# A change to a kernel

A Trainium2 kernel in raw Bass. Each change is traced through the code before it is run; then its result is given, and at the end why.

## The inputs

From the reference program:

~~~python
kernel_name = 'mk_gnn_preln_d2_gnn_r64_27f813'
~~~

The reference program's inputs, by name, type and shape:

~~~text
x: float32 [256, 1024]
src: int32 [8448]
dst: int32 [8448]
edge_weight: float32 [8448]
L0_gnn_W_hh: float32 [2048, 1024]
L0_gnn_b_hh: float32 [1024]
L0_gnn_W_oo: float32 [2048, 1024]
L0_gnn_b_oo: float32 [1024]
L0_gnn_W_ho: float32 [2048, 1024]
L0_gnn_b_ho: float32 [1024]
L0_gnn_W_a: float32 [1024, 1]
L0_gnn_b_a: float32 [1]
L0_gnn_W_hn: float32 [2048, 1024]
L0_gnn_b_hn: float32 [1024]
L0_gnn_W_on: float32 [2048, 1024]
L0_gnn_b_on: float32 [1024]
L1_gnn_bias: float32 [1024]
~~~

## The kernel

This version passes the check below. Parts that the changes do not touch are left out, as marked.

~~~python
import concourse.bass as bass
from concourse import mybir
from contextlib import ExitStack
P = 128
N = 256
NT = N // P
D = 1024
KC = D // P
HALF = 512
E = 8448
ET = E // P
NH = 64
OO_TILES = 5
BEFORE_OO = 48
HO = list(range(1 + OO_TILES, ET))
OO = list(range(1, 1 + OO_TILES))
LOT = 3
HH_LOT = 6
FEW_LOT = 9
def lots():
    end = len(HO) - LOT
    parts = [HO[i:i + LOT] for i in range(0, BEFORE_OO, LOT)] + [OO[:LOT], OO[LOT:]]
    parts += [HO[i:i + LOT] for i in range(BEFORE_OO, end, LOT)] + [HO[end:end + 2], HO[end + 2:]]
    parts.insert(HH_LOT, [0])
    return parts
LOTS = lots()
NLOTS = len(LOTS)
EARLY = list(range(1 + OO_TILES))
ENTRY = [len(EARLY) + sum(map(len, LOTS[:g])) for g in range(NLOTS + 1)]
COUNTED = EARLY + [t for lot in LOTS for t in lot if t > OO_TILES]
NTH = {t: i for i, t in enumerate(COUNTED)}
LTH = {t: i for i, t in enumerate(t for lot in LOTS for t in lot)}
LAST_OO = [OO[-1] in lot for lot in LOTS].index(True)
GATHERED = [t for lot in LOTS for t in lot if t != 0]
PLACE = {t: i for i, t in enumerate(GATHERED)}
WSLOTS = 5
HALVES = 4
NP = 12
NQ = 8
RING = 9
WRING = 6
LRING = 6
SPLIT = 2 * KC
HH = 2 * KC
PLAIN = 3 * KC
JOBS = 4 * KC
PRE_HEAD = 5
PRE_GQ = 4
PRE_T = 2
PRE = PRE_HEAD + PRE_GQ + PRE_T
TOPS = SPLIT + HH - PRE + PLAIN
CHUNKS = TOPS + 2 * KC
PACE = [2, 1, 2, 1, 2] * 3 + [1, 1, 2, 2, 1]
JOBS_FROM = 3
JOBS_IN = [0] * JOBS_FROM + PACE + [0] * (NLOTS - JOBS_FROM - len(PACE))
LATE_TOP, LAST_TOP = 5, 6
FREED = len(GATHERED) - NP
LAST_SLOT = [(FREED + n) % NP for n in range(2 * (KC - LAST_TOP))]
ROWS_AT = FREED + len(LAST_SLOT)
ROW_SLOT = ROWS_AT % NP
HN_AT = ROWS_AT + NT
HN_IN_GP = 4
HN_SLOT = [(HN_AT + k) % NP for k in range(HN_IN_GP)]
BREP_AT = HN_AT + HN_IN_GP
BREP_SLOT = BREP_AT % NP
BIASES = 5
LOW0 = 32
NEG = -3.0e38
EPS = 1e-5
TAIL = (0, 1)
FREED_Q = len(GATHERED) - NQ
LATE_TILES, LAST_TILES, HN_TILES = 56, 61, 62
assert BREP_AT < len(GATHERED)
assert FREED_Q % NQ + 3 <= NQ
assert ROW_SLOT + NT <= NP
def uses_before(q):
    gone = q - WSLOTS
    if gone < SPLIT:
        return gone + 1
    return gone + PRE + 1 if gone < TOPS else TOPS + PRE + (gone - TOPS) // 2 + 1
def gnn_block(nc, x, edge_ids, edge_w, weights, bias_rows, w_a, b_a, l1_bias, out):
    f32, f32r, bf16, i32 = mybir.dt.float32, mybir.dt.float32r, mybir.dt.bfloat16, mybir.dt.int32
    ALU = mybir.AluOpType
    ACT = mybir.ActivationFunctionType
    AX = mybir.AxisListType
    h_rows = nc.dram_tensor("h_rows", (N, D), f32, kind="Internal").ap()
    p_ho = nc.dram_tensor("p_ho", (N, D), f32, kind="Internal").ap()
    q_ho = nc.dram_tensor("q_ho", (N, D), f32, kind="Internal").ap()
    p_oo = nc.dram_tensor("p_oo", (N, D), f32, kind="Internal").ap()
    q_oo = nc.dram_tensor("q_oo", (N, D), f32, kind="Internal").ap()
    by_tile = lambda t: t.rearrange("(a p) d -> p a d", p=P)
    ctx = ExitStack()
    with ctx:
        sb = lambda name, shape, dt: ctx.enter_context(nc.sbuf_tensor(name, shape, dt))
        pb = lambda name, shape, dt: ctx.enter_context(nc.psum_tensor(name, shape, dt))
        sem = lambda name: ctx.enter_context(nc.semaphore(name))
        def shared(*makes):
            with ExitStack() as part:
                return [part.enter_context(nc.sbuf_tensor(*m)) for m in makes]
        _, hsT = shared(("t_low", [P, 2, NT, D], f32), ("hsT", [P, 2, KC, P], f32))
        x1, AT, Wd, h2, h2T = shared(("x1", [P, NT, D], f32), ("AT", [P, NT, N], f32), ("Wd", [P, NT, N], f32),
                                     ("h2", [P, NT, N], f32), ("h2T", [P, NT, N], f32))
        T = sb("T", [P, 3, NT, D], f32)
        W = sb("W", [P, WSLOTS, D], f32)
        hT = sb("hT", [P, KC, N], f32)
        Wh, Wl, hTh, hTl = shared(("Wh", [P, HALVES, D], f32r), ("Wl", [P, HALVES, D], f32r),
                                  ("hTh", [P, KC, N], f32r), ("hTl", [P, KC, N], f32r))
        _, inv, off, Z, Ex, zT = shared(("gq_low", [P, FREED_Q % NQ, D], f32), ("inv", [P, NT, N], f32),
# ... lines 109 to 111 left out
        RW = sb("RW", [P, WRING, 2, N], f32r)
        _, pre_l = shared(("rl_low", [P, D], f32), ("pre_l", [P, 2, D], f32))
        RL = sb("RL", [P, LRING, 2, N], f32r)
# ... lines 115 to 118 left out
        hn_w = [Gp[:, slot, :] for slot in HN_SLOT]
        hn_w += [W[:, (TOPS + 2 * LAST_TOP + n) % WSLOTS, :] for n in range(KC - HN_IN_GP)]
        rows_h = Gp[:, ROW_SLOT:ROW_SLOT + NT, :]
        brep = Gp[:, BREP_SLOT, :]
        wa = sb("wa", [P, D], f32)
        biases = sb("biases", [LOW0 + 32, D], f32r)
        selr = sb("selr", [LOW0 + 32, BIASES], f32r)
        ids = sb("ids", [P, ET, 2], i32)
        idf = sb("idf", [P, ET, 2], f32)
        ewh = sb("ewh", [P, ET], f32r)
        ewl = sb("ewl", [P, ET], f32r)
        selk = sb("selk", [LOW0 + 32, 3 * NH], f32r)
        sel = sb("sel", [LOW0 + 32, BIASES], f32)
        ident = sb("ident", [P, P], f32)
        iota = sb("iota", [P, N], f32)
        zero = sb("zero", [P, HALF], bf16)
        bar = sb("bar", [P, 1], f32)
        st = sb("st", [P, NT, 2, 6], f32)
        mv = sb("mv", [P, NT, 2], f32)
        sd = sb("sd", [P, NT], f32)
        rs = sb("rs", [P, NT], f32)
        nb = sb("nb", [P, NT], f32)
        epst = sb("epst", [P, 1], f32)
        minus = sb("minus", [P, 1], f32)
        unit = sb("unit", [P, 1], f32)
        warm = sb("warm", [P, 1], f32)
        lg = sb("lg", [P, 2, LOT], f32)
        lgh = sb("lgh", [P, 2, LOT], f32r)
        lgl = sb("lgl", [P, 2, LOT], f32)
        ew = sb("ew", [P, ET], f32)
        brow, = shared(("brow", [LOW0 + 32, D], f32))
        few = sb("few", [P, 2, NT, N], f32)
        pre_f, = shared(("pre_f", [P, 3, D], f32))
        L_few = sb("L_few", [P, 2, NT, N], f32)
        inv_few = sb("inv_few", [P, 2, NT, N], f32)
        off_few = sb("off_few", [P, 2, NT, N], f32)
        mx = sb("mx", [P, 2, NT], f32)
# ... lines 156 to 160 left out
        A = sb("A", [P, NT, N], f32)
        den = sb("den", [P, NT], f32)
        pre = [pre_f[:, n, :] for n in (1, 2, 0)] + [pre_l[:, n, :] for n in range(2)]
        pre += [Gq[:, HALVES + n, :] for n in range(PRE_GQ)] + [T[:, 1, n, :] for n in range(PRE_T)]
        psG = pb("psG", [P, 4, HALF], f32)
        psB = pb("psB", [P, 2, HALF], f32)
        psA = pb("psA", [P, NT, N], f32)
        psW = pb("psW", [P, NT, N], f32)
# ... lines 169 to 177 left out
        s_pre = [sem(f"early_w_in{n}") for n in range(PRE)]
        s_hi, s_lo, s_wused = sem("w_high_made"), sem("w_low_made"), sem("w_used")
# ... lines 180 to 186 left out
        s_v = sem("vector_step")
# ... lines 188 to 202 left out
        s_AT, s_ATc, s_up = sem("AT_made"), sem("AT_copied"), [sem("update_made0"), sem("update_made1")]
        s_Wd, s_st2, s_sd2, s_nb2, s_h2 = sem("Wd_copied"), sem("var2"), sem("std2"), sem("norm2"), sem("h2_made")
# ... lines 205 to 212 left out
        ALL_JOBS = SPLIT + HH + JOBS
        block = ctx.enter_context(nc.Block())
        @block.sync
        def _(sp):
            for t in range(NT):
                sp.dma_start(xs[:, t, :], by_tile(x)[:, t, :]).then_inc(s_x[t], 16)
            def load(q):
                row = (q if q < SPLIT else q + PRE) * P
                sp.dma_start(W[:, q % WSLOTS, :], weights[row:row + P, :]).then_inc(s_w[q % WSLOTS], 16)
            def load_pre(n):
                sp.dma_start(pre[n], weights[(SPLIT + n) * P:(SPLIT + n + 1) * P, :]).then_inc(s_pre[n], 16)
            sp.dma_start(ids[:, :, :], edge_ids).then_inc(s_ids, 16)
            for q in range(WSLOTS):
# ... lines 226 to 231 left out
            for q in range(WSLOTS, TOPS + 2 * LATE_TOP):
                if q - WSLOTS < SPLIT:
                    sp.wait_ge(s_lo, q - WSLOTS + 1)
                else:
                    sp.wait_ge(s_wused, uses_before(q))
                load(q)
                if HALVES < q < SPLIT and q % 2 and q // 2 - 2 < PRE_HEAD:
# ... lines 239 to 242 left out
                elif q == SPLIT + HALVES:
                    for n in range(PRE_HEAD, PRE_HEAD + PRE_GQ):
                        sp.wait_ge(s_wused, min(SPLIT + n - PRE_HEAD - HALVES + 1, SPLIT))
                        load_pre(n)
                if q == 2 * WSLOTS:
                    sp.dma_start(wa[:, :], w_a.broadcast_to((P, D))).then_inc(s_wa, 16)
            def load_top(k):
                for q in range(TOPS + 2 * k, TOPS + 2 * k + 2):
                    sp.wait_ge(s_wused, uses_before(q))
                    load(q)
            def load_last(n):
                sp.wait_ge(s_used, FREED + n + 1)
                row = (TOPS + PRE + 2 * LAST_TOP + n) * P
                sp.dma_start(top_w[n], weights[row:row + P, :]).then_inc(s_top[n], 16)
            def load_hn(k):
                if k < HN_IN_GP:
                    sp.wait_ge(s_used, HN_AT + k + 1)
                else:
                    sp.wait_ge(s_wused, uses_before(TOPS + 2 * LAST_TOP + k - HN_IN_GP))
                sp.dma_start(hn_w[k], weights[(CHUNKS + PRE + k) * P:(CHUNKS + PRE + k + 1) * P, :]
                             ).then_inc(s_hn[k], 16)
# ... lines 264 to 276 left out
            sp.wait_ge(s_tab[2], 16)
            sp.dma_start(x1[:, 1, :], x[P:N, :]).then_inc(s_xlo, 16)
            sp.dma_start(x1[:, 0, 0:HALF], x[0:P, 0:HALF]).then_inc(s_xlo, 16)
            for rows, place_of in ((lower, upper), (upper, lower)):
                sp.dma_start(x1[place_of, 0, HALF:D], x[rows, HALF:D]).then_inc(s_xlo, 16)
            sp.wait_ge(s_ylo, 1)
            sp.dma_start(out[0:P, N:HALF], x1[:, 0, N:HALF]).then_inc(s_out, 16)
            for rows, place_of in ((lower, upper), (upper, lower)):
                sp.dma_start(out[rows, HALF:D], x1[place_of, 0, HALF:D]).then_inc(s_out, 16)
            sp.wait_ge(s_ylo, 2)
            sp.dma_start(out[P:N, N:D], x1[:, 1, N:D]).then_inc(s_out, 16)
            for n, t in enumerate(TAIL):
                sp.wait_ge(s_o, n + 1)
                sp.dma_start(by_tile(out)[:, t, 0:N], x1[:, t, 0:N]).then_inc(s_out, 16)
            sp.wait_ge(s_out, 16 * (2 * NT + 2))
        @block.gpsimd
        def _(pool):
# ... lines 294 to 300 left out
            nc.gpsimd.iota(iota[:, :], pattern=[[1, N]], base=0, channel_multiplier=0,
                           allow_small_or_imprecise_dtypes=True)
            pool.wait_ge(s_pool, 3)
            nc.gpsimd.affine_select(out=ident[:, :], in_=ident[:, :], compare_op=ALU.not_equal, fill=1.0, base=0,
                                    pattern=[[-1, P]], channel_multiplier=1)
            nc.gpsimd.affine_select(out=sel[:, :], in_=sel[:, :], compare_op=ALU.not_equal, fill=1.0, base=0,
                                    pattern=[[-1, BIASES]], channel_multiplier=1).then_inc(s_pool, 1)
            pool.wait_ge(s_pool, 4)
            nc.gpsimd.affine_select(out=sel[:, :], in_=sel[:, :], compare_op=ALU.not_equal, fill=1.0, base=-LOW0,
                                    pattern=[[-1, BIASES]], channel_multiplier=1).then_inc(s_const, 1)
            pool.wait_ge(s_ids, 16)
            nc.gpsimd.tensor_copy(idf[:, :, :], ids[:, :, :]).then_inc(s_idf, 1)
            pool.wait_ge(s_hst, 16)
            for c in range(2):
                nc.gpsimd.indirect_dma_start(out=hs[:, c, :], out_offset=None, in_=h_rows,
                                             in_offset=bass.IndirectOffsetOnAxis(ap=ids[:, 0, c:c + 1], axis=0)
                                             ).then_inc(s_hg[c], 16)
            def p_rows(i):
                if i >= NP:
                    pool.wait_ge(s_used, i - NP + 1)
                elif i == 0:
                    pool.wait_ge(s_tab[0], 32)
                    pool.wait_ge(s_hT, 4)
                elif i == NP - 2:
                    pool.wait_ge(s_hsT, 4)
                t = GATHERED[i]
                if t == 1:
                    pool.wait_ge(s_tab[2], 16)
                nc.gpsimd.indirect_dma_start(out=Gp[:, i % NP, :], out_offset=None, in_=p_oo if t <= OO_TILES else p_ho,
                                             in_offset=bass.IndirectOffsetOnAxis(ap=ids[:, t, 0:1], axis=0)
                                             ).then_inc(s_gp[i % NP], 16)
            def q_rows(i):
                if i >= NQ:
                    pool.wait_ge(s_sum, i - NQ + 1)
                elif i == 0:
                    pool.wait_ge(s_tab[1], 32)
                elif i >= HALVES:
                    pool.wait_ge(s_wused, SPLIT + PRE_HEAD + i - HALVES + 1)
                t = GATHERED[i]
                if t == 1:
                    pool.wait_ge(s_tab[3], 16)
                nc.gpsimd.indirect_dma_start(out=Gq[:, i % NQ, :], out_offset=None, in_=q_oo if t <= OO_TILES else q_ho,
                                             in_offset=bass.IndirectOffsetOnAxis(ap=ids[:, t, 1:2], axis=0)
                                             ).then_inc(s_gq[i % NQ], 16)
            for i in range(NP):
                p_rows(i)
            for i in range(NQ):
                q_rows(i)
            for i in range(NQ, len(GATHERED)):
                q_rows(i)
                if i - NQ + NP < len(GATHERED):
                    p_rows(i - NQ + NP)
        @block.scalar
        def _(act):
            act.wait_ge(s_eps, 1)
            nc.scalar.activation(warm[:, :], epst[:, :], ACT.Sqrt)
            for t in range(NT):
                act.wait_ge(s_var, t + 1)
                nc.scalar.activation(sd[:, t:t + 1], mv[:, t, 1:2], ACT.Sqrt, bias=epst[:, 0:1]).then_inc(s_sd, 1)
                act.wait_ge(s_nb, t + 1)
                nc.scalar.activation(h[:, t, :], xs[:, t, :], ACT.Relu, bias=nb[:, t:t + 1],
# ... lines 362 to 364 left out
            def high(q):
                act.wait_ge(s_w[q % WSLOTS], 16 * (q // WSLOTS + 1))
                if q >= HALVES:
                    act.wait_ge(s_wused, q - HALVES + 1)
                nc.scalar.copy(Wh[:, q % HALVES, :], W[:, q % WSLOTS, :]).then_inc(s_hi, 1)
            def highs(q0, q1):
                for q in range(q0, q1):
                    high(q)
            def evac_even(unit):
                if unit:
                    act.wait_ge(s_tab[0], 32)
                for t in range(NT):
                    if t == 0:
                        act.wait_ge(s_half, unit + 1)
                    else:
                        act.wait_ge(s_wused, (unit + 1) * KC)
                    nc.scalar.copy(T[:, 0, t, 0:HALF], psG[:, 2 * t, :]).then_inc(s_evac, 1)
                    act.wait_ge(s_evac, 2 * unit + t + 1)
                    act.wait_ge(s_evd, 2 * unit + t + 1)
                    act.dma_start(by_tile((p_ho, q_ho)[unit])[:, t, :], T[:, 0, t, :]).then_inc(s_tab[unit], 16)
            def evac(jobs, table):
                act.wait_ge(s_wused, jobs)
                for b in range(2 * NT):
                    nc.scalar.copy(T[:, table, b // 2, b % 2 * HALF:(b % 2 + 1) * HALF], psG[:, b, :]
                                   ).then_inc(s_evac, 1)
            def store(copied, table, dram, stored):
                act.wait_ge(s_evac, copied)
                act.dma_start(by_tile(dram), T[:, table, :, :]).then_inc(stored, 16)
# ... lines 393 to 411 left out
            for r in range(4):
                highs(KC + 4 + r, KC + 5 + r)
                act.wait_ge(s_hsT, r + 1)
                nc.scalar.copy(hsT[:, r // 2, 4 * (r % 2):4 * (r % 2) + 4, :],
                               psB[:, r % 2, :].rearrange("p (k e) -> p k e", e=P)).then_inc(s_hsTc, 1)
            evac_even(1)
            for n, row in enumerate((2, 3, 2)):
                nc.scalar.copy(selk[:, n * NH:(n + 1) * NH], sel[:, row:row + 1].broadcast_to((LOW0 + 32, NH))
                               ).then_inc(s_selk, 1)
            def weight_products(first, tiles):
                for i, t in enumerate(tiles):
                    w = NTH[t]
                    act.wait_ge(s_ohs, first + i + 1)
                    if w >= WRING:
                        act.wait_ge(s_counted, w - WRING + 1)
                    for half, val in enumerate((ewh, ewl)):
                        last = nc.scalar.activation(RW[:, w % WRING, half, :], ohs[:, (first + i) % RING, :].bitcast(f32),
                                                    ACT.Copy, scale=val[:, t:t + 1].bitcast(f32))
                    last.then_inc(s_wprod, 1)
            def logit_product(g, i, half, val):
                n = LTH[LOTS[g][i]]
                if half == 0 and n >= LRING:
                    act.wait_ge(s_placed, n - LRING + 1)
                elif half == 0:
                    act.wait_ge(s_wused, SPLIT + PRE_HEAD)
                return nc.scalar.activation(RL[:, n % LRING, half, :], ohs[:, (ENTRY[g] + i) % RING, :].bitcast(f32),
                                            ACT.Copy, scale=val[:, g % 2, i:i + 1])
            def logit_products(g):
                size, first = len(LOTS[g]), LTH[LOTS[g][0]]
                if LOTS[g][0]:
                    act.wait_ge(s_used, PLACE[LOTS[g][-1]] + 1)
                else:
                    act.wait_ge(s_hh, 1)
                nc.scalar.copy(lgh[:, g % 2, 0:size], lg[:, g % 2, 0:size]).then_inc(s_lgh, 1)
                logit_product(g, 0, 0, lg)
                act.wait_ge(s_lgh, g + 1)
                for i in range(size):
                    nc.scalar.activation(lgl[:, g % 2, i:i + 1], lgh[:, g % 2, i:i + 1].bitcast(f32), ACT.Identity,
                                         bias=lg[:, g % 2, i:i + 1], scale=-1.0).then_inc(s_lgl, 1)
                for i in range(size):
                    if i:
                        logit_product(g, i, 0, lg)
                    act.wait_ge(s_lgl, first + i + 1)
                    logit_product(g, i, 1, lgl).then_inc(s_lprod, 1)
            def guard_counts():
                act.wait_ge(s_counted, ET)
                act.wait_ge(s_sum, FREED_Q + 1)
                nc.scalar.activation(inv[:, :, :], psC, ACT.Relu, bias=minus[:, 0:1]).then_inc(s_cm, 1)
                nc.scalar.activation(off[:, :, :], psC, ACT.Relu, bias=unit[:, 0:1], scale=-1.0).then_inc(s_cm, 1)
                act.wait_ge(s_cm, 2)
                nc.scalar.activation(off[:, :, :], off[:, :, :], ACT.Identity, bias=bar[:, 0:1], scale=NEG).then_inc(s_cm, 1)
            def lot_weights(g):
                if LOTS[g][0] > OO_TILES:
                    weight_products(ENTRY[g], LOTS[g])
# ... lines 466 to 471 left out
            for g in range(NLOTS):
# ... lines 473 to 479 left out
                if g == 1:
                    act.wait_ge(s_wused, SPLIT + HH)
                    for half in range(2):
                        nc.scalar.copy(T[:, 2, 0, half * HALF:(half + 1) * HALF], psG[:, half, :]).then_inc(s_hhc, 1)
                if g == HH_LOT or g == LAST_OO:
                    act.wait_ge(s_placed, LTH[LOTS[g][-1]] + 1)
# ... lines 486 to 502 left out
            for c in range(NT):
# ... lines 504 to 506 left out
                if c == 0:
                    act.wait_ge(s_AT, 1)
                    nc.scalar.copy(AT[:, :, 0:P], psB[:, 1, 0:N].rearrange("p (j n) -> p j n", n=P)).then_inc(s_ATc, 1)
            nc.scalar.activation(warm[:, :], epst[:, :], ACT.Sqrt)
            act.wait_ge(s_zT, 1)
            nc.scalar.copy(zT[:, :, :], whole(psW).rearrange("p (k n) -> p k n", n=NH)).then_inc(s_zTc, 1)
            for n, t in enumerate(TAIL):
                act.wait_ge(s_st2, n + 1)
                nc.scalar.activation(sd[:, t:t + 1], mv[:, t, 1:2], ACT.Sqrt, bias=epst[:, 0:1]).then_inc(s_sd2, 1)
            for n, t in enumerate(TAIL):
                act.wait_ge(s_nb2, n + 1)
# ... lines 518 to 524 left out
        def _(dve):
            steps = [0]
            def mark(ins):
                steps[0] += 1
                ins.then_inc(s_v, 1)
                return steps[0]
            def chain(ins):
                dve.wait_ge(s_v, mark(ins))
            def half_stats(t, b):
                chain(nc.vector.bn_stats(st[:, t, b, :], xs[:, t, b * HALF:(b + 1) * HALF]))
            def variance(t):
                nc.vector.bn_aggr(mv[:, t, :], st[:, t, :, :].rearrange("p b s -> p (b s)")).then_inc(s_var, 1)
            def norm(t):
                dve.wait_ge(s_sd, t + 1)
                chain(nc.vector.reciprocal(rs[:, t:t + 1], sd[:, t:t + 1]))
                nc.vector.scalar_tensor_tensor(out=nb[:, t:t + 1], in0=mv[:, t, 0:1], scalar=-1.0, in1=rs[:, t:t + 1],
                                               op0=ALU.mult, op1=ALU.mult).then_inc(s_nb, 1)
# ... lines 542 to 551 left out
            def low(q):
                dve.wait_ge(s_hi, q + 1)
                nc.vector.tensor_tensor(Wl[:, q % HALVES, :], W[:, q % WSLOTS, :], Wh[:, q % HALVES, :].bitcast(f32),
                                        ALU.subtract).then_inc(s_lo, 1)
# ... lines 556 to 566 left out
            def evac_odd(unit):
                if unit:
                    dve.wait_ge(s_tab[0], 32)
                for t in range(NT):
                    if t == 0:
                        dve.wait_ge(s_half, unit + 1)
                    else:
                        dve.wait_ge(s_wused, (unit + 1) * KC)
                    nc.vector.tensor_copy(T[:, 0, t, HALF:D], psG[:, 2 * t + 1, :]).then_inc(s_evd, 1)
            for k in range(KC):
                if k == 3:
# ... lines 578 to 585 left out
            def onehot(n, tile):
                if RING <= n < RING + len(EARLY):
                    dve.wait_ge(s_counted, n + 1 - RING)
                elif n >= RING:
                    dve.wait_ge(s_placed, n + 1 - RING - len(EARLY))
                nc.vector.tensor_scalar(ohs[:, n % RING, :], iota[:, :], idf[:, tile, 0:1], None, ALU.is_equal
                                        ).then_inc(s_ohs, 1)
                nc.vector.tensor_scalar(ohd[:, n % RING, :], iota[:, :], idf[:, tile, 1:2], None, ALU.is_equal
                                        ).then_inc(s_ohd, 1)
            def total(i):
                dve.wait_ge(s_gp[i % NP], 16 * (i // NP + 1))
                dve.wait_ge(s_gq[i % NQ], 16 * (i // NQ + 1))
                nc.vector.tensor_tensor(Gp[:, i % NP, :], Gp[:, i % NP, :], Gq[:, i % NQ, :], ALU.add).then_inc(s_sum, 1)
            def logit(i, col):
                dve.wait_ge(s_sum, i + 1)
                nc.vector.scalar_tensor_tensor(out=Gp[:, i % NP, :], in0=Gp[:, i % NP, :], scalar=0.0, in1=wa[:, :],
                                               op0=ALU.max, op1=ALU.mult, accum_out=col).then_inc(s_used, 1)
            def hh_logit(col):
                dve.wait_ge(s_hhc, 2)
                rows = T[:, 2, 0, :]
                nc.vector.scalar_tensor_tensor(out=rows, in0=rows, scalar=0.0, in1=wa[:, :], op0=ALU.max, op1=ALU.mult,
                                               accum_out=col).then_inc(s_hh, 1)
            def lot_onehots(g, k0, k1):
                if g < NLOTS:
                    for k in range(k0, min(k1, len(LOTS[g]))):
                        onehot(ENTRY[g] + k, LOTS[g][k])
            def lot_start(g):
                if g < NLOTS and LOTS[g][0]:
                    total(PLACE[LOTS[g][0]])
            def lot_logits(g):
                if g >= 2:
                    dve.wait_ge(s_lprod, LTH[LOTS[g - 2][-1]] + 1)
                for k, t in enumerate(LOTS[g]):
                    if t and k:
                        total(PLACE[t])
                    if g < NLOTS - 3:
                        lot_onehots(g + 1, k, k + 1 if k + 1 < len(LOTS[g]) else LOT)
                    col = lg[:, g % 2, k:k + 1]
                    if t:
                        logit(PLACE[t], col)
                    else:
                        hh_logit(col)
                    if g == NLOTS - 3 and k == 0:
                        lot_onehots(g + 1, 0, LOT)
                        lot_onehots(g + 2, 0, LOT)
            def few_counts(kind, c):
                dve.wait_ge(s_few, 2)
                dve.wait_ge(s_wused, SPLIT + 2)
                counts, inverse_of, off_of = few[:, kind, c, :], inv_few[:, kind, c, :], off_few[:, kind, c, :]
                chain(nc.vector.tensor_scalar(inverse_of, counts, 1.0, None, ALU.max))
                chain(nc.vector.reciprocal(inverse_of, inverse_of))
                chain(nc.vector.tensor_scalar(off_of, counts, 0.5, NEG, ALU.is_lt, ALU.mult))
                chain(nc.vector.tensor_scalar(off_of, off_of, bar[:, 0:1], None, ALU.add))
            def few_max():
                dve.wait_ge(s_Lfew, 2)
                chain(nc.vector.tensor_tensor(L_few[:, :, :, :], L_few[:, :, :, :], inv_few[:, :, :, :], ALU.mult))
                for c in range(NT):
                    last = mark(nc.vector.tensor_tensor_reduce(out=L_few[:, :, c, :], in0=L_few[:, :, c, :],
                                                               in1=off_few[:, :, c, :], scale=1.0, scalar=NEG, op0=ALU.add,
                                                               op1=ALU.max, accum_out=mx[:, 0, c:c + 1]))
                dve.wait_ge(s_v, last)
                nc.vector.tensor_scalar(nm[:, 0, :], mx[:, 0, :], -1.0, None, ALU.mult).then_inc(s_ef, 1)
            def few_sums():
                dve.wait_ge(s_exf, NT)
                chain(nc.vector.tensor_tensor(L_few[:, :, :, :], L_few[:, :, :, :], few[:, :, :, :], ALU.mult))
                chain(nc.vector.tensor_tensor(A[:, :, :], L_few[:, 0, :, :], L_few[:, 1, :, :], ALU.add))
            for n, t in enumerate(EARLY):
                onehot(n, t)
            lot_onehots(0, 0, LOT)
            evac_odd(1)
            lot_start(0)
            for g in range(NLOTS):
# ... lines 658 to 663 left out
                elif g - LAST_OO == 2:
                    few_sums()
            def inverse(c, c0, c1):
                chain(nc.vector.reciprocal(inv[:, c, c0:c1], inv[:, c, c0:c1]))
            def exp_in(c):
                chain(nc.vector.tensor_tensor(Z[:, c, :], psA[:, c, :], inv[:, c, :], ALU.mult))
                chain(nc.vector.tensor_tensor_reduce(out=Z[:, c, :], in0=Z[:, c, :], in1=off[:, c, :], scale=1.0,
                                                     scalar=mx[:, 0, c:c + 1], op0=ALU.add, op1=ALU.max,
                                                     accum_out=mx[:, 1, c:c + 1]))
                nc.vector.tensor_scalar(nm[:, 1, c:c + 1], mx[:, 1, c:c + 1], -1.0, None, ALU.mult)
                nc.vector.tensor_tensor(ed[:, c:c + 1], mx[:, 0, c:c + 1], mx[:, 1, c:c + 1], ALU.subtract).then_inc(s_ed, 1)
            def alphas(c):
                dve.wait_ge(s_ex, c + 1)
                chain(nc.vector.tensor_tensor(Ex[:, c, :], Ex[:, c, :], psC[:, c, :], ALU.mult))
                dve.wait_ge(s_fall, c + 1)
                chain(nc.vector.scalar_tensor_tensor(out=A[:, c, :], in0=A[:, c, :], scalar=fall[:, c:c + 1],
                                                     in1=Ex[:, c, :], op0=ALU.mult, op1=ALU.add,
                                                     accum_out=den[:, c:c + 1]))
                chain(nc.vector.tensor_scalar(den[:, c:c + 1], den[:, c:c + 1], 0.5, None, ALU.max))
                chain(nc.vector.reciprocal(den[:, c:c + 1], den[:, c:c + 1]))
                nc.vector.tensor_scalar(A[:, c, :], A[:, c, :], den[:, c:c + 1], None, ALU.mult).then_inc(s_alpha, 1)
            dve.wait_ge(s_cm, 3)
            chain(nc.vector.tensor_scalar(inv[:, :, :], inv[:, :, :], 1.0, None, ALU.add))
            inverse(0, 0, N)
            dve.wait_ge(s_placed, ET)
            exp_in(0)
            inverse(1, 0, P)
            alphas(0)
            inverse(1, P, N)
            exp_in(1)
            alphas(1)
            dve.wait_ge(s_AT, 2)
            nc.vector.tensor_copy(AT[:, :, P:N], psB[:, 1, N:2 * N].rearrange("p (j n) -> p j n", n=P)).then_inc(s_ATd, 1)
            dve.wait_ge(s_xlo, 16 * 4)
            def new_rows(t, half):
                cols = slice(half * HALF, (half + 1) * HALF)
                dve.wait_ge(s_up[t], half + 1)
                chain(nc.vector.scalar_tensor_tensor(out=x1[:, t, cols], in0=psG[:, 2 * t + half, :], scalar=0.0,
                                                     in1=x1[:, t, cols], op0=ALU.max, op1=ALU.add))
            def rows_stats(t, half):
                return nc.vector.bn_stats(st[:, t, half, :], x1[:, t, half * HALF:(half + 1) * HALF])
            def norm2(n, t):
                dve.wait_ge(s_sd2, n + 1)
                chain(nc.vector.reciprocal(rs[:, t:t + 1], sd[:, t:t + 1]))
                nc.vector.scalar_tensor_tensor(out=nb[:, t:t + 1], in0=mv[:, t, 0:1], scalar=-1.0,
                                               in1=rs[:, t:t + 1], op0=ALU.mult, op1=ALU.mult).then_inc(s_nb2, 1)
            new_rows(1, 0)
            chain(rows_stats(1, 0))
            for half in range(2):
                new_rows(0, half)
                rows_stats(0, half).then_inc(s_stp, 1)
            new_rows(1, 1)
            dve.wait_ge(s_sts, 1)
            nc.vector.bn_aggr(mv[:, 0, :], psS).then_inc(s_st2, 1)
            chain(rows_stats(1, 1))
            nc.vector.bn_aggr(mv[:, 1, :], st[:, 1, :, :].rearrange("p b s -> p (b s)")).then_inc(s_st2, 1)
            for n, t in enumerate(TAIL):
                norm2(n, t)
            dve.wait_ge(s_lb, 16)
            for t in TAIL:
                nc.vector.tensor_tensor(x1[:, t, N:D], x1[:, t, N:D], brep[:, N:D], ALU.add).then_inc(s_ylo, 1)
            for n, t in enumerate(TAIL):
                dve.wait_ge(s_y, n + 1)
                nc.vector.tensor_tensor(x1[:, t, 0:N], x1[:, t, 0:N], (psW, psA)[t][:, 0, :], ALU.add).then_inc(s_o, 1)
        @block.tensor
        def _(pe):
            pe.wait_ge(s_const, 1)
            for t in range(NT):
                pe.wait_ge(s_h, t + 1)
                for b in range(4):
                    for i in range(2):
                        k = 2 * b + i
                        last = nc.tensor.transpose(hT_banks[b][:, (2 * i + t) * P:(2 * i + t + 1) * P],
                                                   h[:, t, k * P:(k + 1) * P], ident[:, :])
                    if t == NT - 1:
                        last.then_inc(s_hT, 1)
            def clear(bank):
                nc.tensor.matmul(bank, zero[:, 0:P], zero[:, :], start=True, stop=False, skip_group_check=True)
            def free(bank, unit):
                if unit < 2:
                    pe.wait_ge(s_evd if bank % 2 else s_evac, 2 * unit + bank // 2 + 1)
                else:
                    pe.wait_ge(s_evac, 4 * unit - 4 + bank + 1)
            def split_chunk(q, k, opened):
                pe.wait_ge(s_lo, q + 1)
                s = q % HALVES
                for t in range(NT):
# ... lines 751 to 757 left out
                    if k == KC - 1 and t == 0:
                        ins.then_inc(s_half, 1)
                ins.then_inc(s_wused, 1)
            def bias(row, rows, bank, unit):
                for half in range(2):
                    free(bank + half, unit)
                    nc.tensor.matmul(psG[rows, bank + half, :],
                                     selr[:, row:row + 1].broadcast_to((LOW0 + 32, rows.stop - rows.start)),
                                     biases[:, half * HALF:(half + 1) * HALF], start=True, stop=False,
                                     skip_group_check=True)
# ... lines 768 to 780 left out
            for k in range(KC):
                split_chunk(KC + k, k, True)
                r = k
                if r < 4:
# ... lines 785 to 788 left out
                    for q in range(4):
                        kk = 4 * (r % 2) + q
                        last = nc.tensor.transpose(psB[:, r % 2, q * P:(q + 1) * P],
                                                   hs[:, r // 2, kk * P:(kk + 1) * P], ident[:, :])
                    last.then_inc(s_hsT, 1)
            def chunk_in(q):
                pe.wait_ge(s_w[q % WSLOTS], 16 * (q // WSLOTS + 1))
            def place(maps, bank, slot):
                for c in range(NT):
                    for m in maps:
                        ins = nc.tensor.matmul(bank[:, c, :], ohd[:, slot, c * P:(c + 1) * P], m,
                                               start=False, stop=False, skip_group_check=True)
                return ins
            def count(first, tiles):
                for i, t in enumerate(tiles):
                    slot, w = (first + i) % RING, NTH[t]
                    pe.wait_ge(s_ohs, first + i + 1)
                    pe.wait_ge(s_ohd, first + i + 1)
                    if t == HO[0]:
                        pe.wait_ge(s_few, 2)
                        clear(psB[:, 0, :])
                    if t > OO_TILES:
                        place([ohs[:, slot, :]], psC, slot)
                    pe.wait_ge(s_wprod, w + 1)
                    place([RW[:, w % WRING, half, :] for half in range(2)], psW, slot).then_inc(s_counted, 1)
            def early_counts():
                clear(psB[:, 1, :])
                clear(psB[:, 0, :])
                pe.wait_ge(s_ohs, len(EARLY))
                pe.wait_ge(s_ohd, len(EARLY))
                for n, t in enumerate(EARLY):
                    last = place([ohs[:, n % RING, :]], psF if t == 0 else psC, n % RING)
                    if t in (0, OO[-1]):
                        last.then_inc(s_fewc, 1)
            def lot_count(g):
                if g < NLOTS and LOTS[g][0] > OO_TILES:
                    count(ENTRY[g], LOTS[g])
            def lot_place(g):
                for i, t in enumerate(LOTS[g]):
                    n = LTH[t]
                    if t == 0:
                        pe.wait_ge(s_few, 1)
                        clear(psB[:, 1, :])
                    elif t == 1:
                        pe.wait_ge(s_Lfew, 1)
                        clear(psB[:, 1, :])
                    bank = psF if t <= OO_TILES else psA
                    pe.wait_ge(s_lprod, n + 1)
                    place([RL[:, n % LRING, half, :] for half in range(2)], bank, (ENTRY[g] + i) % RING
                          ).then_inc(s_placed, 1)
            pe.wait_ge(s_hsTc, 4)
            early_counts()
            bias(1, everyone, 0, 1)
            for c in range(2):
                for k in range(KC):
                    n = c * KC + k
                    q = SPLIT + n - PRE
                    if n < PRE:
                        pe.wait_ge(s_pre[n], 16)
                    else:
                        chunk_in(q)
                    rows = pre[n] if n < PRE else W[:, q % WSLOTS, :]
                    for half in range(2):
                        last = nc.tensor.matmul(psG[:, half, :], hsT[:, c, k, :], rows[:, half * HALF:(half + 1) * HALF],
                                                start=False, stop=c == 1 and k == KC - 1, skip_group_check=True)
                    last.then_inc(s_wused, 1)
                    i = n - 2
                    if 0 <= i < len(EARLY):
                        count(i, EARLY[i:i + 1])
                    elif i == 6:
                        lot_count(0)
                    elif i == 8:
                        lot_count(1)
                    elif i == 9:
                        lot_place(0)
            def job(j):
                u, k = divmod(j, KC)
                if u < 3:
                    q = SPLIT + HH - PRE + j
                    s = q % WSLOTS
                    chunk_in(q)
                    if u == 0 and k == 0:
                        pe.wait_ge(s_hhc, 2)
                        free(2, 1)
                        free(3, 1)
                    if u == 1 and k == 0:
                        for t in range(NT):
                            bias(4, everyone, 2 * t, 2)
                    for t in range(NT):
                        for half in range(2):
                            if u > 1 and k == 0:
                                free(2 * t + half, 1 + u)
                            last = nc.tensor.matmul(psG[:, 2 * t + half, :], hT[:, k, t * P:(t + 1) * P],
                                                    W[:, s, half * HALF:(half + 1) * HALF],
                                                    start=u != 1 and k == 0, stop=k == KC - 1, skip_group_check=True)
                    last.then_inc(s_wused, 1)
                    return
                q = TOPS + 2 * k
                if k == 0:
                    bias(3, everyone, 2, 4)
                    pe.wait_ge(s_selk, 3)
                    for half in range(2):
                        free(half, 4)
                        nc.tensor.matmul(psG[:, half, :], selk[:, half * NH:half * NH + P],
                                         biases[:, half * HALF:(half + 1) * HALF], start=True, stop=False,
                                         skip_group_check=True)
                if k < LAST_TOP:
                    chunk_in(q)
                    on, hn = W[:, q % WSLOTS, :], W[:, (q + 1) % WSLOTS, :]
                else:
                    n = 2 * (k - LAST_TOP)
                    pe.wait_ge(s_top[n], 16)
                    on, hn = top_w[n], top_w[n + 1]
                for half in range(2):
                    nc.tensor.matmul(psG[:, 2 + half, :], hT[:, k, P:N], on[:, half * HALF:(half + 1) * HALF],
                                     start=False, stop=False, skip_group_check=True)
                if k < LAST_TOP:
                    chunk_in(q + 1)
                else:
                    pe.wait_ge(s_top[n + 1], 16)
                for half in range(2):
                    cols = slice(half * HALF, (half + 1) * HALF)
                    nc.tensor.matmul(psG[(lower, upper)[half], half, :], hT[:, k, 0:NH], hn[:, cols],
                                     start=False, stop=False, skip_group_check=True)
                    last = nc.tensor.matmul(psG[(upper, lower)[half], half, :], hT[:, k, NH:P], on[:, cols],
                                            start=False, stop=False, skip_group_check=True)
                last.then_inc(s_wused, 1)
            pe.wait_ge(s_hTf, 4)
            jobs = iter(range(JOBS))
            for g in range(1, NLOTS):
                for _ in range(JOBS_IN[g]):
                    job(next(jobs))
                if g < NLOTS - 2:
                    lot_count(g + 1)
                if g == NLOTS - 3:
                    lot_count(g + 2)
                lot_place(g)
            for j in jobs:
                job(j)
            def keep_busy(spare, times):
                for _ in range(times):
                    nc.tensor.matmul(spare, ident[:, :], ident[:, :], start=True, stop=True,
                                     skip_group_check=True)
            def turned(c):
                pe.wait_ge(s_alpha, c + 1)
                for j in range(NT):
                    ins = nc.tensor.transpose(psB[:, 1, c * N + j * P:c * N + (j + 1) * P], A[:, c, j * P:(j + 1) * P],
                                              ident[:, :])
                ins.then_inc(s_AT, 1)
            def sums(k):
                for j in range(NT):
                    ins = nc.tensor.matmul(whole(psW)[:, k * NH:(k + 1) * NH], rows_h[:, j, k * P:(k + 1) * P],
                                           AT[:, j, 0:NH], start=j == 0, stop=j == NT - 1, skip_group_check=True)
                return ins
            def far_rows(half):
                for j in range(NT):
                    ins = nc.tensor.matmul(psG[:, 2 + half, :], AT[:, j, P:N], T[:, 2, j, half * HALF:(half + 1) * HALF],
                                           start=False, stop=j == NT - 1, skip_group_check=True)
                ins.then_inc(s_up[1], 1)
            def hn_rows(half, k):
                return nc.tensor.matmul(psG[(lower, upper)[half], half, :], zT[:, k, :],
                                        hn_w[k][:, half * HALF:(half + 1) * HALF],
                                        start=False, stop=k == KC - 1, skip_group_check=True)
            def on_rows(half, j):
                return nc.tensor.matmul(psG[(upper, lower)[half], half, :], AT[:, j, NH:P],
                                        T[:, 2, j, half * HALF:(half + 1) * HALF],
                                        start=False, stop=j == NT - 1, skip_group_check=True)
            def swapped_stats():
                pe.wait_ge(s_stp, 2)
                nc.tensor.matmul(psS[:, 0:6], ident[:, :], st[:, 0, 0, :], start=True, stop=True, skip_group_check=True)
                nc.tensor.matmul(psS[lower, 6:12], ident[:, upper], st[:, 0, 1, :], start=True, stop=True,
                                 skip_group_check=True)
                nc.tensor.matmul(psS[upper, 6:12], ident[:, lower], st[:, 0, 1, :], start=True, stop=True,
                                 skip_group_check=True).then_inc(s_sts, 1)
            def h2_turned(n, t):
                pe.wait_ge(s_h2, n + 1)
                for j in range(NT):
                    ins = nc.tensor.transpose(psB[:, t, j * P:(j + 1) * P], h2[:, t, j * P:(j + 1) * P], ident[:, :])
                ins.then_inc(s_h2T, 1)
            def second_layer(n, t):
                pe.wait_ge(s_h2Tc, n + 1)
                for j in range(NT):
                    ins = nc.tensor.matmul((psW, psA)[t][:, 0, :], h2T[:, j, t * P:(t + 1) * P], Wd[:, j, :],
                                           start=False, stop=j == NT - 1, skip_group_check=True)
                ins.then_inc(s_y, 1)
            def second_bias(t):
                nc.tensor.matmul((psW, psA)[t][:, 0, :], unit[0:1, 0:1].broadcast_to((1, P)), brep[0:1, 0:N],
                                 start=True, stop=False, skip_group_check=True)
            pe.wait_ge(s_Wd, 1)
# ... lines 978 to 990 left out
            for i in range(KC + NT):
# ... lines 992 to 996 left out
                if i == KC - 1:
                    last.then_inc(s_up[0], 1)
                last = on_rows(0, i) if i < NT else hn_rows(1, i - NT)
            last.then_inc(s_up[0], 1)
            far_rows(1)
            swapped_stats()
# ... lines 1003 to 1010 left out
def kernel(**inputs):
# ... lines 1012 to 1015 left out
    D_ = 1024
    top = lambda w: a[f"L0_gnn_W_{w}"][:D_]
    bot = lambda w: a[f"L0_gnn_W_{w}"][D_:]
    cols = lambda v: v.reshape(-1, 128).T
    both = np.stack([top("on").reshape(-1, 128, D_), top("hn").reshape(-1, 128, D_)], axis=1).reshape(-1, D_)
# ... lines 1021 to 1032 left out
    aps = [nc.dram_tensor(k, v.shape, mybir.dt.from_np(v.dtype), kind="ExternalInput").ap() for k, v in arrays.items()]
    out = nc.dram_tensor("out", a["x"].shape, mybir.dt.float32, kind="ExternalOutput").ap()
# ... lines 1035 to 1037 left out
~~~

## The check

Each version is built for the chip and then run in the instruction-level simulator with its race detector on. The run must end, and the outputs must be finite and agree with the reference within bounds. A version can fail by a data race, a semaphore race, a deadlock, NaN or inf, wrong values, a read of memory that it has not written, or a refusal by the build. The simulator fills memory that was never written with NaN and refuses most reads of bytes that still belong to an earlier tile.

## Change 1, to the kernel above

~~~diff
--- before.py
+++ after.py
@@ -134,6 +134,7 @@
         zero = sb("zero", [P, HALF], bf16)
         bar = sb("bar", [P, 1], f32)
         st = sb("st", [P, NT, 2, 6], f32)
+        st1 = sb("st1", [P, 3, 6], f32)
         mv = sb("mv", [P, NT, 2], f32)
         sd = sb("sd", [P, NT], f32)
         rs = sb("rs", [P, NT], f32)
@@ -700,8 +701,15 @@
                 dve.wait_ge(s_up[t], half + 1)
                 chain(nc.vector.scalar_tensor_tensor(out=x1[:, t, cols], in0=psG[:, 2 * t + half, :], scalar=0.0,
                                                      in1=x1[:, t, cols], op0=ALU.max, op1=ALU.add))
+            def last_rows(n):
+                cols = slice(HALF + n * N, HALF + (n + 1) * N)
+                dve.wait_ge(s_up[1], 2 + n)
+                chain(nc.vector.scalar_tensor_tensor(out=x1[:, 1, cols], in0=psG[:, 3, n * N:(n + 1) * N], scalar=0.0,
+                                                     in1=x1[:, 1, cols], op0=ALU.max, op1=ALU.add))
+                return nc.vector.bn_stats(st1[:, 1 + n, :], x1[:, 1, cols])
             def rows_stats(t, half):
-                return nc.vector.bn_stats(st[:, t, half, :], x1[:, t, half * HALF:(half + 1) * HALF])
+                stats = st1[:, 0, :] if t else st[:, 0, half, :]
+                return nc.vector.bn_stats(stats, x1[:, t, half * HALF:(half + 1) * HALF])
             def norm2(n, t):
                 dve.wait_ge(s_sd2, n + 1)
                 chain(nc.vector.reciprocal(rs[:, t:t + 1], sd[:, t:t + 1]))
@@ -712,11 +720,12 @@
             for half in range(2):
                 new_rows(0, half)
                 rows_stats(0, half).then_inc(s_stp, 1)
-            new_rows(1, 1)
+            chain(last_rows(0))
+            last = mark(last_rows(1))
             dve.wait_ge(s_sts, 1)
             nc.vector.bn_aggr(mv[:, 0, :], psS).then_inc(s_st2, 1)
-            chain(rows_stats(1, 1))
-            nc.vector.bn_aggr(mv[:, 1, :], st[:, 1, :, :].rearrange("p b s -> p (b s)")).then_inc(s_st2, 1)
+            dve.wait_ge(s_v, last)
+            nc.vector.bn_aggr(mv[:, 1, :], st1[:, :, :].rearrange("p b s -> p (b s)")).then_inc(s_st2, 1)
             for n, t in enumerate(TAIL):
                 norm2(n, t)
             dve.wait_ge(s_lb, 16)
@@ -941,10 +950,12 @@
                                            AT[:, j, 0:NH], start=j == 0, stop=j == NT - 1, skip_group_check=True)
                 return ins
             def far_rows(half):
-                for j in range(NT):
-                    ins = nc.tensor.matmul(psG[:, 2 + half, :], AT[:, j, P:N], T[:, 2, j, half * HALF:(half + 1) * HALF],
-                                           start=False, stop=j == NT - 1, skip_group_check=True)
-                ins.then_inc(s_up[1], 1)
+                for c0, c1 in (((0, HALF),), ((0, N), (N, HALF)))[half]:
+                    for j in range(NT):
+                        ins = nc.tensor.matmul(psG[:, 2 + half, c0:c1], AT[:, j, P:N],
+                                               T[:, 2, j, half * HALF + c0:half * HALF + c1],
+                                               start=False, stop=j == NT - 1, skip_group_check=True)
+                    ins.then_inc(s_up[1], 1)
             def hn_rows(half, k):
                 return nc.tensor.matmul(psG[(lower, upper)[half], half, :], zT[:, k, :],
                                         hn_w[k][:, half * HALF:(half + 1) * HALF],
~~~

### Trace

1. The diff, hunk by hunk.
- `st1 = sb("st1", [P, 3, 6], f32)`: a new SBUF buffer, 72 bytes per partition.
- New DVE helper `last_rows(n)`: waits on `s_up[1]` for `2 + n`, reads `psG[:, 3, n*N:(n+1)*N]`, updates `x1[:, 1, 512+256n : 768+256n]`, and writes `st1[:, 1+n, :]`.
- `rows_stats`: for t = 1 it writes `st1[:, 0, :]`; for t = 0 it still writes `st[:, 0, half, :]`.
- DVE tail: `new_rows(1, 1)` and `rows_stats(1, 1)` become `last_rows(0)` and `last_rows(1)`; the second is marked on `s_v`, and `bn_aggr` for row tile 1 reads 18 values from `st1`.
- PE `far_rows(half)`: half 0 is one pass over 512 columns; half 1 is two passes over bank 3 of `psG`, columns 0:256 and 256:512, with one `s_up[1]` increment each.

2. Space and first writers. `st1` adds 72 bytes, small growth; a full total cannot be formed because several allocations are left out. `st1[:, 0, :]` is written by `chain(rows_stats(1, 0))`, `st1[:, 1, :]` by `chain(last_rows(0))`, and `st1[:, 2, :]` by the marked `last_rows(1)`. All three come before the `bn_aggr` that reads them, so no third of the buffer is read as NaN.

3. Is `st[:, 1]` still read by anyone? `swapped_stats` reads `st[:, 0, 0, :]` and `st[:, 0, 1, :]` only. Those come from `rows_stats(0, half)`, whose branch `if t else st[:, 0, half, :]` keeps them. The old reader of `st[:, 1]` in the DVE tail is replaced. Nothing printed reads a stale slot.

4. Semaphore values on `s_up[1]`. `far_rows(0)` runs its outer loop once, over `(0, 512)`: value 1. `far_rows(1)` runs it twice: values 2 and 3. DVE waits are 1 in `new_rows(1, 0)`, then 2 and 3 in `last_rows`. All increments come from PE matmuls, which the Trainium skill says complete in program order. The waits are satisfiable and each value names one producer.

5. `s_v` counting. `last_rows(n)` chains its `scalar_tensor_tensor` first, so `x1` is complete before `bn_stats` reads it. `chain(last_rows(0))` marks and waits; `last = mark(last_rows(1))` marks only. Next, `dve.wait_ge(s_sts, 1)` and the `bn_aggr` of tile 0 come, then `dve.wait_ge(s_v, last)`. The tile-0 aggregate does not increment `s_v`, so `last` is the right count. The same-engine read-after-write is covered.

6. Can the moved `s_sts` wait deadlock? PE calls `far_rows(1)` and then `swapped_stats()`, which waits `s_stp >= 2`. Both `s_stp` increments come from `rows_stats(0, 0)` and `rows_stats(0, 1)`, before `last_rows(0)`. The two `last_rows` need only `far_rows(1)`, which precedes that wait on PE. There is no cycle.

7. Arithmetic of the columns. For c0, c1 = 0, 256 the moving operand is `T[:, 2, j, 512:768]`; for 256, 512 it is `T[:, 2, j, 768:1024]`. Outputs have 256 columns each, 1 KiB, inside one bank. All use `start=False`, so no matmul here clears `has_written`, and the second pass leaves the first pass's sums intact. `x1` columns 512:768 and 768:1024 match. `scalar_tensor_tensor` takes one PSUM tensor input, which is legal for VectorE.

8. Aggregation over unequal groups: 512, 256, 256 elements. Could `bn_aggr` weigh the three equally? Each `bn_stats` record is six values, and the flattened `st1` is 18 values, three records. The Trainium skill does not say how the aggregate weighs them. If the record carries its count, the mean and variance over 1024 come out right. This remains open as a minor doubt about values.

9. PSUM banks. `psG` is `[P, 4, HALF]` fp32: 2048 bytes per index, so `psG[:, 3, :]` is exactly one bank. In the old code DVE touched it only after both matmuls over all 512 columns, because the increment stood on the last. Now the trips of `far_rows(1)` are:
- c0 = 0, j = 0 and j = 1: writes columns 0:256, then `s_up[1]` becomes 2.
- c0 = 256, j = 0 and j = 1: writes columns 256:512, then `s_up[1]` becomes 3.

Between value 2 and value 3 PE waits for nothing. DVE passes `dve.wait_ge(s_up[1], 2)` and issues a read of `psG[:, 3, 0:256]` on all 128 partitions, while PE may be writing `psG[:, 3, 256:512]` on all 128 partitions. Bytes are disjoint, but bank and all four quadrants are the same.

10. Does another wait order these two? DVE work before the read is `new_rows(0, 1)`, waiting on `s_up[0] >= 2`, and its stats. That increment is issued by PE before `far_rows(1)` begins, so it gives no order after the second column pass. `s_sts`, which PE raises after `far_rows(1)`, is waited on only after `last_rows(1)`. In the other direction, nothing in `far_rows` waits on DVE. So the read in `last_rows(0)` and the two matmuls at c0 = 256 are unordered. The Trainium skill states that a TensorE write and a VectorE read of one bank and quadrant at the same time raise `PSUM_COLLISION`, even at disjoint columns, and that guarding must go by bank and quadrant.

11. Is sharing a bank already done elsewhere, so that the checker would tolerate it? In the passing code `turned(0)` and `turned(1)` write two halves of `psB[:, 1, :]`, and ACT copies the first half. There `turned(1)` waits `s_alpha >= 2`, hence `alphas(1)` and `s_ex >= 2`. The exponential that raises it is in a left-out line; if it sits in ACT's `c` loop, ACT's copy at c = 0 precedes it. `evac_even` and `evac_odd` take whole banks, after `s_half` for t = 0 and after `s_wused` for t = 1, and `new_rows(0, half)` reads bank 0 or 1 after its last matmul. These printed places keep to whole banks; the new read does not.

12. Weighing. Counts, semaphores, operands and column ranges hold. The unequal-group aggregate is a small doubt. The unordered PE write and DVE read of bank 3 stands on every schedule as an ordering fault, and it would be met before any output is compared. DVE must first finish tile 0's second half, so actual overlap depends on timing, and a checker that goes only by bytes could let it through. The forecast is a reported PSUM bank conflict.

Verdict before the run: it fails with a data race (chance of passing: 27 in 100).

### Result

The version failed with a data race.

~~~text
PsumBankConflict: PSUM bank conflict (core 0): DVE READ(psG) and the earlier PE WRITE(psG) both use PSUM bank 3, partitions 0-31, and nothing orders them: the earlier instruction is PE instruction #1131 and engine DVE is only synchronized with PE instructions through #1129.
Prior Instruction I-3914 :  PE Matmult out=[dt.float32@psG_set+1792:[[2048, 128], [1, 256]]] in=[dt.float32@T_set+5888:[[6144, 128], [1, 256]], dt.float32@AT_set+384:[[512, 128], [1, 128]]] start_tensor_calc=False stop_tensor_calc=True tile_size=(128, 128) tile_position=(0, 0)  update:S[update_made1]++1
Current Instruction I-2360 : DVE TensorScalarPtr wait:S[update_made1]>=2 out=[dt.float32@x1_set+1536:[[2048, 128], [1, 256]]] in=[dt.float32@psG_set+1536:[[2048, 128], [1, 256]], 0, dt.float32@x1_set+1536:[[2048, 128], [1, 256]]] op0=AluOpType.max reverse0=False op1=AluOpType.add reverse1=False apply_transpose=False is_tensor_scalar_addr=False is_scalar_tensor_tensor=True is_tensor_tensor_scan=False negate_second_output=False  update:S[vector_step]++1
~~~

## Why change 1 failed

Another version passed the same check. Against the failing version (the hunks that bear on the fault; 7 others are left out):

~~~diff
--- before.py
+++ after.py
@@ -701,15 +705,8 @@
                 dve.wait_ge(s_up[t], half + 1)
                 chain(nc.vector.scalar_tensor_tensor(out=x1[:, t, cols], in0=psG[:, 2 * t + half, :], scalar=0.0,
                                                      in1=x1[:, t, cols], op0=ALU.max, op1=ALU.add))
-            def last_rows(n):
-                cols = slice(HALF + n * N, HALF + (n + 1) * N)
-                dve.wait_ge(s_up[1], 2 + n)
-                chain(nc.vector.scalar_tensor_tensor(out=x1[:, 1, cols], in0=psG[:, 3, n * N:(n + 1) * N], scalar=0.0,
-                                                     in1=x1[:, 1, cols], op0=ALU.max, op1=ALU.add))
-                return nc.vector.bn_stats(st1[:, 1 + n, :], x1[:, 1, cols])
             def rows_stats(t, half):
-                stats = st1[:, 0, :] if t else st[:, 0, half, :]
-                return nc.vector.bn_stats(stats, x1[:, t, half * HALF:(half + 1) * HALF])
+                return nc.vector.bn_stats(st[:, t, half, :], x1[:, t, half * HALF:(half + 1) * HALF])
             def norm2(n, t):
                 dve.wait_ge(s_sd2, n + 1)
                 chain(nc.vector.reciprocal(rs[:, t:t + 1], sd[:, t:t + 1]))
@@ -720,12 +717,11 @@
             for half in range(2):
                 new_rows(0, half)
                 rows_stats(0, half).then_inc(s_stp, 1)
-            chain(last_rows(0))
-            last = mark(last_rows(1))
+            new_rows(1, 1)
             dve.wait_ge(s_sts, 1)
             nc.vector.bn_aggr(mv[:, 0, :], psS).then_inc(s_st2, 1)
-            dve.wait_ge(s_v, last)
-            nc.vector.bn_aggr(mv[:, 1, :], st1[:, :, :].rearrange("p b s -> p (b s)")).then_inc(s_st2, 1)
+            chain(rows_stats(1, 1))
+            nc.vector.bn_aggr(mv[:, 1, :], st[:, 1, :, :].rearrange("p b s -> p (b s)")).then_inc(s_st2, 1)
             for n, t in enumerate(TAIL):
                 norm2(n, t)
             dve.wait_ge(s_lb, 16)
@@ -950,12 +945,10 @@
                                            AT[:, j, 0:NH], start=j == 0, stop=j == NT - 1, skip_group_check=True)
                 return ins
             def far_rows(half):
-                for c0, c1 in (((0, HALF),), ((0, N), (N, HALF)))[half]:
-                    for j in range(NT):
-                        ins = nc.tensor.matmul(psG[:, 2 + half, c0:c1], AT[:, j, P:N],
-                                               T[:, 2, j, half * HALF + c0:half * HALF + c1],
-                                               start=False, stop=j == NT - 1, skip_group_check=True)
-                    ins.then_inc(s_up[1], 1)
+                for j in range(NT):
+                    ins = nc.tensor.matmul(psG[:, 2 + half, :], AT[:, j, P:N], T[:, 2, j, half * HALF:(half + 1) * HALF],
+                                           start=False, stop=j == NT - 1, skip_group_check=True)
+                ins.then_inc(s_up[1], 1)
             def hn_rows(half, k):
                 return nc.tensor.matmul(psG[(lower, upper)[half], half, :], zT[:, k, :],
                                         hn_w[k][:, half * HALF:(half + 1) * HALF],
~~~

The repeated loop in `far_rows(1)` puts an `s_up[1]` increment after each half of one PSUM bank. After columns 0:256 of `psG[:, 3, :]` the value is 2, and PE goes on without a wait to columns 256:512. `last_rows(0)` passes `dve.wait_ge(s_up[1], 2)` and reads columns 0:256 of the same bank.

The message names the pair. I-3914 writes `psG_set+1792`, which is 3·512 + 256. Its `T_set+5888` is 4096 + 1024 + 768, so j = 1 of the second pass, PE #1131. I-2360 reads `psG_set+1536` over 256 columns, and DVE is synchronized only through #1129, likely the incrementing matmul of the first pass.

The bytes are disjoint. The rule, from the skill's PSUM page and enforced in the message, goes by bank and 32-partition quadrant.

The repair restores one pass over 512 columns with a single increment on the last matmul, and `new_rows(1, 1)` waits for it. That is a cure: PE finishes the bank before DVE reads it, which is also what protected the version before the change.

A chip would be harmed whenever the two accesses overlap: the skill page gives `PSUM_COLLISION` and mostly wrong data for colliding reads. Whether they overlap in this kernel is not run.

The trace in hindsight. The forecast was right. Step 9 decided it, and step 10 confirmed that no other wait orders the pair.

Step 11 is false in "These printed places keep to whole banks": ACT's copy of `psB[:, 1, 0:N]` takes 256 of the bank's 512 columns. There the order comes from the `s_alpha` wait, with the exponential on a left-out line, so that step also rests on unseen code.

The result settles step 12's doubt about "a checker that goes only by bytes": it goes by bank. Step 8's doubt about unequal groups stays open; the passing version aggregates two equal 512-column records for tile 1, so it does not raise the question.

To carry over. When a change splits a matmul's columns and signals each part so that VectorE can start early, check whether the parts share a PSUM bank and quadrant. A read of the finished columns still conflicts with a TensorE write to the rest of that bank unless a wait orders them.
